# A change to a kernel

A Trainium2 kernel in raw Bass. Each change is traced through the code before it is run; then its result is given, and at the end why.

## The inputs

From the reference program:

~~~python
kernel_name = 'mk_adj_ffn_d1_adj_r2_2ec9cd'
~~~

The reference program's inputs, by name, type and shape:

~~~text
x: float32 [4096, 128]
adj: int32 [4096, 4096]
L0_gnn_inlayer2: float32 [4096, 128]
L0_gnn_W: float32 [128, 128]
L0_gnn_b: float32 [128]
L0_gnn_w1: float32 [128]
L0_gnn_b1: float32 [1]
L0_gnn_w2: float32 [128]
L0_gnn_b2: float32 [1]
L0_ffn_gate_w: float32 [128, 8]
L0_ffn_gate_b: float32 [8]
L0_ffn_W1: float32 [8, 128, 256]
L0_ffn_b1: float32 [8, 256]
L0_ffn_W2: float32 [8, 256, 128]
L0_ffn_b2: float32 [8, 128]
~~~

## The kernel

This version passes the check below. Parts that the changes do not touch are left out, as marked.

~~~python
from contextlib import ExitStack
import concourse.bass as bass
from concourse import mybir
P = 128
ALU = mybir.AluOpType
ACT = mybir.ActivationFunctionType
F32 = mybir.dt.float32
F16 = mybir.dt.float16
U8 = mybir.dt.uint8
U32 = mybir.dt.uint32
I32 = mybir.dt.int32
AX_X = mybir.AxisListType.X
RMAX = bass.bass_isa.ReduceOp.max
SLOPE = 0.01
STEEP = 1.0 - SLOPE
LN_EPS = 1e-5
X_SCALE = 1024.0
W_SCALE = 256.0
C_SCALE = 64.0
def gnn_moe_kernel(nc, x, adj, in2, gnn_w, gnn_b, gnn_w1, gnn_b1, gnn_w2, gnn_b2,
                   gate_w, gate_b, W1, b1, W2, b2, shares, out):
    N, D = x.shape
    E, _, H = W1.shape
    NK = N // P
    ST = 512
    NS = N // ST
    TS = ST // P
    Q = 4
    QJ = N // Q
    NB = QJ // P
    PR = 64
    NP = ST // PR
    PS_ = PR // 32
    SLOTS = 4
    CR = 4
    FC = H // P
    LAG = 3
    assert D == P and NS % 2 == 0 and E % 4 == 0 and FC == 2 and NP == 2 * SLOTS
    with ExitStack() as ctx:
        def sb(name, shape, dt=F32):
            return ctx.enter_context(nc.sbuf_tensor(name, shape, dt))
        def sem(name):
            return ctx.enter_context(nc.semaphore(name))
        bank = ctx.enter_context(nc.psum_tensor("bank", [P, 8, 512], F32))
        stage = sb("stage", [P, SLOTS, PS_, QJ], I32)
        maskT = sb("maskT", [P, 2, ST // 32, NB, 32, 4], U8)
        mask = sb("mask", [P, 2, PS_, QJ], U8)
        g_row = sb("g_row", [P, N])
        Y = sb("Y", [P, NK, D])
        x2 = sb("x2", [P, NK, D])
        share1 = sb("share1", [P, N])
        share2 = sb("share2", [P, N])
        share3 = sb("share3", [P, N])
        c = sb("c", [P, CR, ST])
        w1h = sb("w1h", [P, E, H], F16)
        w1l = sb("w1l", [P, E, H], F16)
        w2h = sb("w2h", [P, E * FC, D], F16)
        w2l = sb("w2l", [P, E * FC, D], F16)
        in2_j = share1[:, :].rearrange("p (k d) -> p k d", d=D)
        xin = in2_j
# ... lines 61 to 78 left out
        all_max = sb("all_max", [P, 3])
        tmp = sb("tmp", [P, 8])
        bias_g = sb("bias_g", [P, 1])
        bias_r = sb("bias_r", [P, 1])
# ... lines 83 to 98 left out
        empty = sb("empty", [P, ST], F16)
        all_h = sb("all_h", [P, D + 1], F16)
        all_l = sb("all_l", [P, D + 1], F16)
        rinv = sb("rinv", [P, TS])
        st2 = sb("st2", [P, TS, 6])
        mv2 = sb("mv2", [P, TS, 2])
        sd2 = sb("sd2", [P, TS])
        warm = sb("warm", [P, 1])
        rs2 = sb("rs2", [P, TS])
        xn2 = sb("xn2", [P, TS, D])
        xs = sb("xs", [P, TS, D])
        xown = sb("xown", [P, TS, D])
        gate_sb = sb("gate_sb", [P, E])
        gateb_sb = sb("gateb_sb", [P, E])
        order = sb("order", [P, E])
        b1_sb = sb("b1_sb", [E * FC, P])
        b1T = sb("b1T", [P, E * FC])
        b2_sb = sb("b2_sb", [2 * E, D])
        b2h = sb("b2h", [2 * E, D], F16)
        b2l = sb("b2l", [2 * E, D], F16)
        stage32 = stage[:].rearrange("p a b c -> p (a b c)").bitcast(F32)
        h = stage32[:, 0:2 * FC * ST].rearrange("p (r f t) -> p r f t", r=2, f=FC)
        hw = stage32[:, 2 * FC * ST:4 * FC * ST].rearrange("p (r f t) -> p r f t", r=2, f=FC)
        at32 = maskT[:].rearrange("p a b c d e -> p (a b c d e)").bitcast(F32)
        HR = 4
        hh = at32[:, 0:HR * FC * ST // 2].bitcast(F16).rearrange("p (r f t) -> p r f t", r=HR, f=FC)
        hl = at32[:, HR * FC * ST // 2:HR * FC * ST].bitcast(F16).rearrange("p (r f t) -> p r f t", r=HR, f=FC)
        gr = share1[:, :]
        lg = gr[:, 0:256].rearrange("p (n e) -> p n e", e=E)
        pr = gr[:, 256:512].rearrange("p (n e) -> p n e", e=E)
        code = gr[:, 512:768].rearrange("p (n e) -> p n e", e=E)
        sel1 = gr[:, 768:1024].rearrange("p (n e) -> p n e", e=E)
        sel2 = gr[:, 1024:1280].rearrange("p (n e) -> p n e", e=E)
        rowv = gr[:, 1280:1280 + 4 * NK].rearrange("p (v n) -> p v n", v=4)
        cwT = gr[0:2 * E, 1664:1664 + N // 2].bitcast(F16)
        cwR = gr[:, 3712:3712 + 3 * P].rearrange("p (b t) -> p b t", b=3)
        wb = share3[:, :].rearrange("p (e t) -> p e t", e=E)
        cw16 = gr[:, 1408:1408 + NK * E].bitcast(F16).rearrange("p (n e) -> p n e", e=2 * E)
        y_sb = c[:, 0, :]
        out_sb = c[:, 1, :].rearrange("p (t d) -> p t d", d=D)
        prod1, prod2 = Y, x2
        w_rep = c[:, 2, 0:2 * P].rearrange("p (v d) -> p v d", v=2)
        b_rep = c[:, 2, 2 * P:3 * P]
        G = c[:, 3, 0:2 * D].rearrange("p (v d) -> p v d", v=2)
        small_in = sem("small_in")
        late_in = sem("late_in")
        in2_in = [sem(f"in2_in{i}") for i in range(2)]
        xj_in = sem("xj_in")
        xn_in = sem("xn_in")
# ... lines 148 to 185 left out
        n_ready = sem("n_ready")
        post_step = sem("post_step")
        empty_ready = sem("empty_ready")
        mv2_ready = sem("mv2_ready")
# ... lines 190 to 222 left out
        out_free = sem("out_free")
        def need(eng, s, v):
            if not (isinstance(v, int) and v <= 0):
                eng.wait_ge(s, v)
        def by_chunk(t):
            return t.rearrange("(q b a e) d -> q a b e d", q=Q, b=NB, a=32, e=4)
# ... lines 229 to 232 left out
        ROWS = (1, 2, 5, 6, 7, 0)
        CONV_POOL, CONV_DVE = (0,), (1, 2, 3, 6)
        AHEAD = 8
        ROUTE = ((0, NK - 2 * TS, 0), (NK - 2 * TS, NK, 1))
        BA = (3, 6, 0)
        GROUPS = ((0, 16), (16, NK - 2 * TS), (NK - 2 * TS, NK))
        block = ctx.enter_context(nc.Block())
        @block.sync
        def _(sp):
            half = NB // 2
            def load_adj(s, p):
                need(sp, conv_done, s * NP + p - SLOTS + 1)
                for q in range(Q):
                    sp.dma_start(stage[32 * q:32 * q + 32, p % SLOTS], adj_v[s * NP + p, q]).then_inc(adj_in[p % SLOTS], 16)
            for b in (0, half):
                for q in range(Q):
                    sp.dma_start(dst_k(in2_j, q)[:, b:b + half],
                                 by_chunk(in2)[q].rearrange("a b e d -> a b (e d)")[:, b:b + half]).then_inc(in2_in[b // half], 16)
            load_adj(0, 0)
            for q in range(Q):
                sp.dma_start(dst_k(x_j, q), by_chunk(x)[q].rearrange("a b e d -> a b (e d)")).then_inc(xj_in, 16)
            for p in range(1, NP):
                load_adj(0, p)
            for p in range(SLOTS):
                load_adj(1, p)
            sp.wait_ge(f2_made, 2)
            sp.dma_start(x2[:], x.rearrange("(n p) d -> p n d", p=P)).then_inc(xn_in, 16)
            for p in range(SLOTS, NP):
                load_adj(1, p)
            for p in range(SLOTS):
                load_adj(2, p)
            sp.wait_ge(y_rows, NK + 1)
            sp.wait_ge(xin_made, 1)
            sp.dma_start(w1raw, W1.rearrange("e d f -> d e f")).then_inc(w_in, 16)
            sp.dma_start(w2raw, W2.rearrange("e (c f) d -> f (e c) d", c=FC)).then_inc(w_in, 16)
            for p in range(SLOTS, NP):
                load_adj(2, p)
            with sp.Fori(3, NS) as s:
                for p in range(NP):
                    load_adj(s, p)
            def share_out(g):
                n0, n1 = GROUPS[g]
                sp.wait_ge(cwr_copied, g + 1)
                sp.dma_start(shares.rearrange("e (n p) -> n e p", p=P)[n0:n1],
                             cwR[0:(n1 - n0) * E, g]).then_inc(shares_out, 16)
            def share_in(st, half):
                es = slice(half * E // 2, (half + 1) * E // 2)
                src = shares[es, bass.ds(st * ST, ST)].rearrange("(a e) t -> a e t", a=1).to_broadcast([P, E // 2, ST])
                sp.dma_start(wb[:, es], src).then_inc(wb_in[half], 16)
            def store(st):
                sp.wait_ge(out_added, st + 1)
                sp.dma_start(out_v[st], out_sb).then_inc(out_free, 16)
            def next_shares(st, half):
                sp.wait_ge(hw_done, (st - 1) * E + (half + 1) * E // 2)
                share_in(st, half)
            sp.wait_ge(wsplit, 2)
            share_out(0)
            share_out(1)
            sp.wait_ge(shares_out, 32)
            share_in(0, 0)
            share_in(0, 1)
            next_shares(1, 0)
            next_shares(1, 1)
            next_shares(2, 0)
            store(0)
            next_shares(2, 1)
            share_out(2)
            sp.wait_ge(shares_out, 48)
            with sp.Fori(3, NS) as st:
                next_shares(st, 0)
                store(st - 2)
                next_shares(st, 1)
            store(NS - 2)
            store(NS - 1)
            sp.wait_ge(out_free, 16 * NS + 1)
        @block.gpsimd
        def _(pool):
            pool.memset(ident[:], 0.0).then_inc(pool_step, 1)
            pool.memset(all_rows[:, D:D + 1], float(N))
            for e in range(E):
                pool.memset(order[:, e:e + 1], float(E - e))
            pool.wait_ge(pool_step, 1)
            pool.affine_select(out=ident[:], in_=ident[:], compare_op=ALU.not_equal, fill=1.0, base=0,
                               pattern=[[-1, P]], channel_multiplier=1).then_inc(pool_step, 1)
            pool.wait_ge(pool_step, 2)
            pool.tensor_copy(ident16[:], ident[:])
            pool.tensor_copy(back[:, 0:D - 1], ident[:, 0:D - 1])
            pool.tensor_scalar(back[:, D - 1:D], ident[:, D - 1:D], -1.0, None, ALU.add)
            pool.tensor_copy(back[:, D:D + 1], ident[:, D - 1:D]).then_inc(pool_step, 1)
            pool.wait_ge(pool_step, 3)
            pool.drain().then_inc(pool_const, 1)
            pool.wait_ge(g_copied, 1)
            for n in range(2):
# ... lines 326 to 329 left out
            for p in CONV_POOL:
                pool.wait_ge(adj_in[p % SLOTS], 64 * (p // SLOTS + 1))
                pool.tensor_scalar(mask[:, p % 2], stage[:, p % SLOTS], 0.0, None, ALU.is_gt).then_inc(conv_done, 1)
            pool.wait_ge(pmax_ready, 1)
            pool.partition_all_reduce(all_max[:], part_max[:], P, RMAX).then_inc(amax_ready, 1)
# ... lines 335 to 350 left out
            def split(n, raw, hi, lo):
                pool.wait_ge(w_in, 32)
                pool.tensor_scalar(raw, raw, W_SCALE, None, ALU.mult).then_inc(w_step, 1)
                pool.wait_ge(w_step, 2 * n + 1)
                pool.tensor_copy(hi, raw).then_inc(w_step, 1)
                pool.wait_ge(w_step, 2 * n + 2)
                pool.tensor_tensor(lo, raw, hi, ALU.subtract).then_inc(wsplit, 1)
            def post(s):
                own = x2[:, bass.ds(s * TS, TS), :]
                pool.tensor_copy(xown[:], own)
                pool.drain()
                pool.wait_ge(att_ready, s + 1)
                pool.tensor_tensor(xs[:], xn2[:], xown[:], ALU.add).then_inc(xs_ready, 1)
                pool.tensor_tensor(own, xn2[:], xown[:], ALU.add).then_inc(x2_kept, 1)
                pool.drain()
# ... lines 366 to 369 left out
            split(1, w2raw, w2h[:], w2l[:])
            with pool.Fori(2, NS - 1) as s:
                post(s)
            pool.wait_ge(xs_ready, NS)
            pool.tensor_copy(x2[:, (NS - 1) * TS:NS * TS, :], xs[:]).then_inc(x2_kept, 1)
        @block.scalar
        def _(act):
# ... lines 377 to 384 left out
            for n, (dst, src) in enumerate(small):
                if len(src.shape) == 3:
                    src = src.rearrange("p a e -> p (a e)")
                act.dma_start(dst, src).then_inc(small_in if n < 4 else late_in, 16)
            def convert(s, p):
                act.wait_ge(adj_in[p % SLOTS], 64 * (s * 2 + p // SLOTS + 1))
                need(act, turned, s * NP + p - 1)
                act.activation(mask[:, p % 2], stage[:, p % SLOTS], ACT.Sigmoid, bias=sig_bias[:],
                               scale=1000.0).then_inc(conv_done, 1)
# ... lines 394 to 411 left out
            def post_a(s, par):
                act.wait_ge(c_used, s * NK + NK)
                act.activation(oT[:], bank[:, par, :], ACT.Copy).then_inc(oT_copied, 1)
            def post_b(s):
                act.wait_ge(rinv_ready, s + 1)
                for t in range(TS):
                    ins = act.activation(xn2[:, t], sums[:, t // 2, t % 2, 0:D], ACT.Copy, scale=rinv[:, t:t + 1])
                ins.then_inc(att_ready, 1)
            def post_std(s):
                act.wait_ge(mv2_ready, s + 1)
                act.activation(sd2[:], mv2[:, :, 1], ACT.Sqrt, bias=eps[:]).then_inc(sd2_ready, 1)
            def post_c(s):
                if not (isinstance(s, int) and s == NS - 1):
                    act.wait_ge(x2_kept, s + 1)
                act.wait_ge(nmr_ready, s + 1)
                for t in range(TS):
                    ins = act.activation(xn2[:, t], xs[:, t], ACT.Identity, bias=nmr[:, t:t + 1], scale=rs2[:, t:t + 1])
                ins.then_inc(xn2_ready, 1)
            def post_d(s):
                act.wait_ge(xt_ready, s + 1)
                act.activation(xh[:, bass.ds(s * ST, ST)], bank[:, 5, :], ACT.Copy, scale=X_SCALE).then_inc(xh_ready, 1)
            def route_exp(n0, n1, r):
                act.wait_ge(lgd_ready, r + 1)
                act.activation(pr[:, n0:n1], lg[:, n0:n1], ACT.Exp).then_inc(pr_ready, 1)
            def route_copy(n0, n1, r):
                for g in (2,) if r else (0, 1):
                    rows = (GROUPS[g][1] - GROUPS[g][0]) * E
                    act.wait_ge(cwr_ready, 3 if r else 2)
                    act.activation(cwR[0:rows, g], bank[0:rows, 4, P * g:P * g + P], ACT.Copy).then_inc(cwr_copied, 1)
                for n in range(n0, n1, 8):
                    m = min(8, n1 - n)
                    src = bank[0:2 * E, 7 if r else BA[n // 8], 0:m * P // 2].bitcast(F16)
                    act.wait_ge(cwt_ready, n // 8 + 1)
                    act.activation(cwT[:, P * n:P * (n + m)], src, ACT.Copy).then_inc(cwt_copied, 1)
            def supertile(s, par, first=False, last=False):
                for p in range(NP):
                    if first:
                        for k in range(AHEAD + 4 * p, min(AHEAD + 4 * p + 4, NK)):
                            act.activation(Y[:, k, 0:D - 1], x_j[:, k, 0:D - 1], ACT.Identity, bias=nmru[:, k:k + 1],
                                           scale=ru[:, k:k + 1]).then_inc(y_rows, 1)
                    if not last:
                        convert(s + 1, p)
                    if p == 0 and not first:
                        post_a(s - 1, 1 - par)
                    if last and p == 0:
                        route_exp(*ROUTE[0])
                    if p == 2 and not first:
                        post_b(s - 1)
                    if p == 3 and not first:
                        post_std(s - 1)
                    if p == 4 and not first:
                        post_c(s - 1)
                    if p == 5 and not first:
                        post_d(s - 1)
            for p in range(NP):
                if p not in CONV_DVE + CONV_POOL:
                    act.wait_ge(conv_done, p)
                    convert(0, p)
            act.wait_ge(y_rows, AHEAD + 1)
            supertile(0, 0, first=True)
            with act.Fori(0, NS // 2 - 1) as i:
                supertile(i * 2 + 1, 1)
                supertile(i * 2 + 2, 0)
            supertile(NS - 1, 1, last=True)
            route_copy(*ROUTE[0])
            act.activation(warm[:], eps[:], ACT.Gelu)
            post_a(NS - 1, 1)
            def gelu(j, e):
                for f in range(FC):
                    act.wait_ge(h_ready, FC * j + f + 1)
                    if f == 0:
                        need(act, hw_done, j - 1)
                    act.activation(h[:, e % 2, f], bank[:, 2 * ((e + 1) % 2) + f, :], ACT.Gelu,
                                   bias=b1T[:, FC * e + f:FC * e + f + 1],
                                   scale=1.0 / (X_SCALE * W_SCALE)).then_inc(gelu_done, 1)
            def high(j, e):
                act.wait_ge(hw_done, j + 1)
                need(act, ffn2_done, j + 1 - HR)
                act.activation(hh[:, e % HR], hw[:, e % 2], ACT.Copy).then_inc(hh_done, 1)
            def copy_y(st):
                act.wait_ge(ffn2_done, (st + 1) * E)
                act.activation(y_sb, bank[:, 6, :], ACT.Copy, scale=1.0 / (C_SCALE * W_SCALE)).then_inc(y_copied, 1)
            def experts(st, first=False, second=False):
                for e in range(E):
                    if e == LAG and not first:
                        copy_y(st - 1)
                    gelu(st * E + e, e)
                    if e or not first:
                        high(st * E + e - 1, (e - 1) % E)
                    if first and e == 3:
                        post_std(NS - 1)
                    if first and e == 4:
                        post_c(NS - 1)
                    if first and e == 5:
                        post_d(NS - 1)
                    if second and e == 1:
                        route_exp(*ROUTE[1])
                    if second and e == 6:
                        route_copy(*ROUTE[1])
            experts(0, first=True)
            experts(1, second=True)
            with act.Fori(2, NS) as st:
                experts(st)
            high(NS * E - 1, E - 1)
            copy_y(NS - 1)
        @block.vector
        def _(dve):
            steps = [0, 0]
            def link(ins):
                steps[0] += 1
                ins.then_inc(dve_step, 1)
                dve.wait_ge(dve_step, steps[0])
            dve.memset(ones[:], 1.0)
            dve.memset(sig_bias[:], -500.0)
            link(dve.memset(eps[:], LN_EPS))
            dve.drain().then_inc(dve_const, 1)
            dve.wait_ge(small_in, 64)
            B1 = 5 * NK // 8
            dve.tensor_scalar(w_rep[:, 0], ones[:], w_col[:, 0:1], None, ALU.mult)
            dve.tensor_scalar(w_rep[:, 1], ones[:], w_col[:, 1:2], None, ALU.mult)
            dve.tensor_scalar(b_rep, ones[:], b_col[:], None, ALU.mult).then_inc(brep_done, 1)
            dve.wait_ge(gc_done, 1)
            dve.tensor_copy(G, bank[:, 4, 0:2 * D].rearrange("p (v d) -> p v d", v=2)).then_inc(g_copied, 1)
            dve.wait_ge(g_copied, 1)
            for n in range(2):
                part = slice(n * NK // 2, (n + 1) * NK // 2)
# ... lines 538 to 545 left out
            def turn(s, p, par):
                dve.wait_ge(conv_done, s * NP + p + 1)
                dve.transpose(at32v[:, par, PS_ * p:PS_ * p + PS_, :].rearrange("p s w -> p (s w)"),
                              mask32[:, p % 2]).then_inc(turned, 1)
            def convert(p):
                dve.wait_ge(adj_in[p % SLOTS], 64 * (p // SLOTS + 1))
                need(dve, turned, p - 1)
                dve.wait_ge(conv_done, p)
                dve.tensor_scalar(mask[:, p % 2], stage[:, p % SLOTS], 0.0, None, ALU.is_gt).then_inc(conv_done, 1)
            def stats(k0, k1):
                for k in range(k0, k1):
                    ins = dve.bn_stats(st1[:, k], x_j[:, k])
                return ins
# ... lines 559 to 561 left out
            dve.wait_ge(f2_made, 2)
            link(dve.tensor_scalar(nf2[:], f2_col[:], -1.0, None, ALU.mult))
            dve.tensor_reduce(part_max[:, 0:1], f1_col[:], AX_X, ALU.max)
            dve.tensor_reduce(part_max[:, 1:2], f2_col[:], AX_X, ALU.max)
# ... lines 566 to 569 left out
            tt = lambda o, a, b, op: dve.tensor_tensor(o, a, b, op)
            link(tt(tmp[:, 0:1], c12[:, 0:1], c12[:, 1:2], ALU.add))
            tt(tmp[:, 1:2], tmp[:, 0:1], F2, ALU.add)
            link(tt(tmp[:, 2:3], F2, NF2, ALU.add))
            link(tt(tmp[:, 3:4], tmp[:, 1:2], F1, ALU.add))
            link(tt(tmp[:, 4:5], tmp[:, 3:4], tmp[:, 2:3], ALU.max))
            link(dve.tensor_scalar(tmp[:, 5:6], tmp[:, 4:5], STEEP, None, ALU.mult))
            dve.scalar_tensor_tensor(bias_g[:], tmp[:, 1:2], STEEP, tmp[:, 5:6], ALU.mult, ALU.subtract)
            dve.scalar_tensor_tensor(bias_r[:], F2, STEEP, tmp[:, 5:6], ALU.mult, ALU.subtract)
            dve.tensor_scalar(bias_u[:], F2, -1.0, None, ALU.mult).then_inc(bias_ready, 1)
            link(stats(B1, NK))
            for k in range(NK):
# ... lines 582 to 596 left out
            def row_chunk(k):
                dve.tensor_scalar(Y[:, k, 0:D - 1], x_j[:, k, 0:D - 1], mv1[:, k, 0:1], ru[:, k:k + 1],
                                  ALU.subtract, ALU.mult).then_inc(y_rows, 1)
# ... lines 600 to 605 left out
            POST = 3
            def post_0(s):
                dve.wait_ge(oT_copied, s + 1)
                dve.tensor_scalar(empty[:], oT[:], 0.0, None, ALU.is_equal).then_inc(empty_ready, 1)
            def post_a(s):
                dve.wait_ge(n_ready, s + 1)
                dve.reciprocal(rinv[:].rearrange("p (b t) -> p b t", b=2), sums[:, :, :, D]).then_inc(rinv_ready, 1)
            def post_sum(s):
                dve.wait_ge(rinv_ready, s + 1)
                for t in range(TS):
                    ins = dve.scalar_tensor_tensor(xs[:, t], sums[:, t // 2, t % 2, 0:D], rinv[:, t:t + 1],
                                                   x2[:, s * TS + t], ALU.mult, ALU.add)
                ins.then_inc(xs_ready, 1)
            def post_b(s, n):
                if n == 0:
                    dve.wait_ge(xs_ready, s + 1)
                    for t in range(TS):
                        ins = dve.bn_stats(st2[:, t], xs[:, t])
                    ins.then_inc(post_step, 1)
                if n == 1:
                    for t in range(TS):
                        ins = dve.bn_aggr(mv2[:, t], st2[:, t])
                    ins.then_inc(mv2_ready, 1)
                if n == 2:
                    dve.wait_ge(sd2_ready, s + 1)
                    dve.reciprocal(rs2[:], sd2[:]).then_inc(post_step, 1)
                if n == 3:
                    dve.scalar_tensor_tensor(nmr[:], mv2[:, :, 0], -1.0, rs2[:], ALU.mult, ALU.mult).then_inc(nmr_ready, 1)
            def post_c(s):
                cols = bass.ds(s * ST, ST)
                dve.wait_ge(xh_ready, s + 1)
                dve.scalar_tensor_tensor(xl[:, cols], bank[:, 5, :], X_SCALE, xh[:, cols], ALU.mult,
                                         ALU.subtract).then_inc(xl_ready, 1)
            def post_d(s):
                halves = bank[:, 7, 0:2 * TS * E].rearrange("p (t v e) -> p t v e", v=2, e=E)
                dve.wait_ge(lgp_ready, s + 1)
                dve.scalar_tensor_tensor(lgl[:], halves[:, :, 1], 1.0 / (X_SCALE * W_SCALE),
                                         gateb_sb[:].unsqueeze(1).to_broadcast([P, TS, E]),
                                         ALU.mult, ALU.add).then_inc(post_step, 1)
                dve.wait_ge(post_step, s * POST + POST)
                dve.scalar_tensor_tensor(lg[:, bass.ds(s * TS, TS), :], halves[:, :, 0], 1.0 / (X_SCALE * W_SCALE),
                                         lgl[:], ALU.mult, ALU.add).then_inc(lg_kept, 1)
            def route_a(n0, n1, r):
                dve.wait_ge(lg_kept, NS - 2 * (1 - r))
                L = lg[:, n0:n1, :]
                link(dve.tensor_reduce(rowv[:, 0, n0:n1], L, AX_X, ALU.max))
                tt(L, L, rowv[:, 0, n0:n1].unsqueeze(2).to_broadcast([P, n1 - n0, E]), ALU.subtract).then_inc(lgd_ready, 1)
            def route_b(n0, n1, r):
                L, Pr, code_, s1, s2 = (t[:, n0:n1, :] for t in (lg, pr, code, sel1, sel2))
                row = lambda v: rowv[:, v, n0:n1]
                tok = lambda v: row(v).unsqueeze(2).to_broadcast([P, n1 - n0, E])
                def mark(ins):
                    steps[0] += 1
                    ins.then_inc(dve_step, 1)
                    return steps[0]
                dve.wait_ge(pr_ready, r + 1)
                dve.tensor_reduce(row(1), Pr, AX_X, ALU.add)
                done = mark(dve.tensor_reduce(row(2), Pr, AX_X, ALU.max))
                for chosen, t in ((s1, Pr), (s2, L)):
                    yield
                    dve.wait_ge(dve_step, done)
                    done = mark(tt(code_, t, tok(2), ALU.is_equal))
                    yield
                    dve.wait_ge(dve_step, done)
                    done = mark(tt(code_, code_, order[:].unsqueeze(1).to_broadcast([P, n1 - n0, E]), ALU.mult))
                    yield
                    dve.wait_ge(dve_step, done)
                    done = mark(dve.tensor_reduce(row(3), code_, AX_X, ALU.max))
                    yield
                    dve.wait_ge(dve_step, done)
                    done = mark(tt(chosen, code_, tok(3), ALU.is_equal))
                    if chosen is s1:
                        yield
                        dve.wait_ge(dve_step, done)
                        done = mark(dve.scalar_tensor_tensor(L, s1, -2.0, Pr, ALU.mult, ALU.add))
                        yield
                        dve.wait_ge(dve_step, done)
                        done = mark(dve.tensor_reduce(row(2), L, AX_X, ALU.max))
                yield
                dve.wait_ge(dve_step, done)
                dve.reciprocal(row(0), row(1))
                done = mark(tt(s1, s1, s2, ALU.add))
                yield
                dve.wait_ge(dve_step, done)
                done = mark(tt(Pr, Pr, s1, ALU.mult))
                yield
                dve.wait_ge(dve_step, done)
                done = mark(dve.scalar_tensor_tensor(Pr, Pr, C_SCALE, tok(0), ALU.mult, ALU.mult))
                yield
                dve.wait_ge(dve_step, done)
                done = mark(dve.tensor_copy(cw16[:, n0:n1, 0:E], Pr))
                yield
                dve.wait_ge(dve_step, done)
                tt(cw16[:, n0:n1, E:2 * E], Pr, cw16[:, n0:n1, 0:E], ALU.subtract).then_inc(cw_ready, 1)
            ROUTE_STEPS = 16
            BN = (12, 13, 17, 18)
            def supertile(s, par, first=False, last=False):
                router = route_b(*ROUTE[0])
                for k in range(NK):
                    if k == 0:
# ... lines 706 to 708 left out
                    need(dve, c_used, s * NK + k - CR + 1)
                    if not first and k in (BN[1], BN[3]):
                        dve.wait_ge(post_step, (s - 1) * POST + (1 if k == BN[1] else 2))
                    dve.scalar_tensor_tensor(
                        c[:, k % CR].rearrange("p (s i) -> p s i", i=32),
                        g_row[:, bass.ds(s * ST, ST)].rearrange("p (s i) -> p s i", i=32), r_col[:, k:k + 1],
                        at[:, par, :, k // 4, k % 4, :], ALU.max, ALU.mult).then_inc(c_ready, 1)
                    if k % 4 == 3 and not last:
                        turn(s + 1, k // 4, 1 - par)
                    if not first and k == 5:
                        post_0(s - 1)
                    if not first and k == 8:
                        post_a(s - 1)
                    if not first and k in BN:
                        post_b(s - 1, BN.index(k))
                    if not first and k == 25:
                        post_c(s - 1)
                    if not first and k == 30:
                        post_d(s - 1)
                    if first and k == 16:
                        dve.wait_ge(late_in, 16 * 7)
                        link(dve.tensor_scalar(gate_hl[:, 0:E], gate_sb[:], W_SCALE, None, ALU.mult))
                        dve.scalar_tensor_tensor(gate_hl[:, E:2 * E], gate_sb[:], W_SCALE, gate_hl[:, 0:E], ALU.mult,
                                                 ALU.subtract).then_inc(gate_split, 1)
                        link(dve.tensor_scalar(b2h[:], b2_sb[:], W_SCALE, None, ALU.mult))
                        dve.scalar_tensor_tensor(b2l[:], b2_sb[:], W_SCALE, b2h[:], ALU.mult,
                                                 ALU.subtract).then_inc(b2_split, 1)
                    if last and k == 3:
                        route_a(*ROUTE[0])
                    if last and 9 <= k < 9 + ROUTE_STEPS:
                        next(router, None)
                    if first and k == NK - 2:
                        dve.wait_ge(S_ready, 1)
                        dve.wait_ge(xn_in, 16)
                        link(dve.tensor_copy(all_rows[:, 0:D], bank[:, 3, 0:D]))
                        link(dve.tensor_scalar(all_rows[:], all_rows[:], ident[:, D - 1:D], None, ALU.mult))
                        link(dve.tensor_copy(all_h[:], all_rows[:]))
                        dve.tensor_tensor(all_l[:], all_rows[:], all_h[:], ALU.subtract).then_inc(all_ready, 1)
            supertile(0, 0, first=True)
            with dve.Fori(0, NS // 2 - 1) as i:
                supertile(i * 2 + 1, 1)
                supertile(i * 2 + 2, 0)
            supertile(NS - 1, 1, last=True)
            def weigh(j, e, st):
                dve.wait_ge(gelu_done, FC * (j + 1))
                if e % (E // 2) == 0:
                    dve.wait_ge(wb_in[e // (E // 2)], 16 * (st + 1))
                need(dve, hl_done, j - 1)
                dve.tensor_tensor(hw[:, e % 2], h[:, e % 2], wb[:, e].unsqueeze(1).to_broadcast([P, FC, ST]),
                                  ALU.mult).then_inc(hw_done, 1)
            def low(j, e):
                dve.wait_ge(hh_done, j + 1)
                need(dve, ffn2_done, j + 1 - HR)
                dve.tensor_tensor(hl[:, e % HR], hw[:, e % 2], hh[:, e % HR], ALU.subtract).then_inc(hl_done, 1)
            def add_out(st):
                dve.wait_ge(yt_ready, st + 1)
                dve.wait_ge(out_free, st * 16 + 1)
                dve.tensor_tensor(out_sb, bank[:, 5, :].rearrange("p (t d) -> p t d", d=D),
                                  x2[:, bass.ds(st * TS, TS), :], ALU.add).then_inc(out_added, 1)
            def experts(st, first=False, second=False):
                router = route_b(*ROUTE[1])
                for e in range(E):
                    if first and e == 0:
                        post_0(NS - 1)
                    if first and e == 1:
                        post_a(NS - 1)
                        post_sum(NS - 1)
                    weigh(st * E + e, e, st)
                    if e or not first:
                        low(st * E + e - 1, (e - 1) % E)
                    if e == LAG + 1 and not first:
                        add_out(st - 1)
                    if first and e in (2, 3):
                        for n in (0, 1) if e == 2 else (2, 3):
                            if n in (1, 3):
                                dve.wait_ge(post_step, (NS - 1) * POST + (n + 1) // 2)
                            post_b(NS - 1, n)
                    if first and e == 5:
                        post_c(NS - 1)
                    if first and e == 7:
                        post_d(NS - 1)
                        dve.wait_ge(x2_kept, NS)
                    if second and e == 0:
                        route_a(*ROUTE[1])
                    if second and 1 <= e < 5:
                        for _ in range(ROUTE_STEPS // 4):
                            next(router, None)
            dve.memset(tmp[:, 7:8], 0.0).then_inc(out_free, 1)
            experts(0, first=True)
            experts(1, second=True)
            with dve.Fori(2, NS) as st:
                experts(st)
            low(NS * E - 1, E - 1)
            add_out(NS - 1)
        @block.tensor
        def _(pe):
            mm = pe.matmul
            pe.wait_ge(brep_done, 1)
            for v in range(2):
                mm(bank[:, 4, D * v:D * v + D], w_rep[:, v], W_sb[:], start=True, stop=True)
            mm(bank[:, 4, 2 * D:2 * D + 2], b_rep, w_col[:], start=True, stop=True).then_inc(gc_done, 1)
            pe.wait_ge(pool_const, 1)
            pe.wait_ge(late_in, 16 * 7)
            pe.transpose(bank[:, 3, 0:E * FC], b1_sb[:], ident[0:E * FC, 0:E * FC]).then_inc(b1_ready, 1)
            for b in range(NB):
                pe.wait_ge(f1_made, 1 if b < NB // 2 else 2)
                need(pe, grow_ready, b - len(ROWS) + 1)
                for e in range(4):
                    k = 4 * b + e
                    ins = mm(bank[:, ROWS[b % len(ROWS)], P * e:P * e + P], f1_col[:, k:k + 1].to_broadcast([P, P]),
                             ident[:], start=True, stop=True)
                ins.then_inc(f1row_ready, 1)
            def post_a(s):
                pe.wait_ge(oT_copied, s + 1)
                for t in range(TS):
                    mm(sums[:, t // 2, t % 2, 0:D + 1], oT[:, P * t:P * t + P], back[:, 0:D + 1], start=True, stop=False)
                    if t == 0:
                        pe.wait_ge(empty_ready, s + 1)
                    mm(sums[:, t // 2, t % 2, 0:D + 1], empty[:, P * t:P * t + P], all_h[:], start=False, stop=False)
                    ins = mm(sums[:, t // 2, t % 2, 0:D + 1], empty[:, P * t:P * t + P], all_l[:], start=False, stop=True)
                ins.then_inc(n_ready, 1)
            def post_b(s):
                pe.wait_ge(xn2_ready, s + 1)
                for t in range(TS):
                    ins = pe.transpose(bank[:, 5, P * t:P * t + P], xn2[:, t], ident[:])
                ins.then_inc(xt_ready, 1)
            def post_c(s):
                pe.wait_ge(xl_ready, s + 1)
                for t in range(TS):
                    toks = bass.ds(s * ST + P * t, P)
                    dst = bank[:, 7, 2 * E * t:2 * E * t + 2 * E]
                    mm(dst, xh[:, toks], gate_hl[:], start=True, stop=False)
                    ins = mm(dst[:, 0:E], xl[:, toks], gate_hl[:, 0:E], start=False, stop=True)
                ins.then_inc(lgp_ready, 1)
            def route(n0, n1, r):
                pe.wait_ge(cw_ready, r + 1)
                for g in (2,) if r else (0, 1):
                    a, b = GROUPS[g]
                    pe.transpose(bank[0:(b - a) * E, 4, P * g:P * g + P],
                                 pr[:, a:b, :].rearrange("p n e -> p (n e)"), ident[:]).then_inc(cwr_ready, 1)
                for n in range(n0, n1, 8):
                    m = min(8, n1 - n)
                    dst = bank[0:2 * E, 7 if r else BA[n // 8], :].bitcast(F16)
                    for t in range(m):
                        ins = pe.transpose(dst[:, P * t:P * t + P], cw16[:, n + t], ident16[:])
                    ins.then_inc(cwt_ready, 1)
            def supertile(s, par, first=False, last=False):
                for k in range(NK):
                    if first:
# ... lines 858 to 860 left out
                    if first and k == NK - 8:
                        pe.wait_ge(xin_sum, 1)
                        pe.wait_ge(gate_split, 1)
                        mm(bank[:, 3, 0:D], ones[:], xin[:, 0], start=True, stop=True).then_inc(S_ready, 1)
                    if not first and k == 4:
                        post_a(s - 1)
                    if not first and k == 19:
                        post_b(s - 1)
                    if not first and k == 24:
                        post_c(s - 1)
                    if last and k == 25:
                        route(*ROUTE[0])
            pe.wait_ge(b1_copied, 1)
            pe.wait_ge(grow_ready, NB)
            supertile(0, 0, first=True)
            pe.wait_ge(all_ready, 1)
            with pe.Fori(0, NS // 2 - 1) as i:
                supertile(i * 2 + 1, 1)
                supertile(i * 2 + 2, 0)
            supertile(NS - 1, 1, last=True)
            pe.wait_ge(wsplit, 2)
            pe.wait_ge(b2_split, 1)
            def ffn1(j, e, st):
                cols = bass.ds(st * ST, ST)
                need(pe, gelu_done, FC * (j - 1))
                for f in range(FC):
                    wh, wl = w1h[:, e, P * f:P * f + P], w1l[:, e, P * f:P * f + P]
                    dst = bank[:, 2 * ((e + 1) % 2) + f, :]
                    mm(dst, wh, xh[:, cols], start=True, stop=False)
                    mm(dst, wh, xl[:, cols], start=False, stop=False)
                    mm(dst, wl, xh[:, cols], start=False, stop=True).then_inc(h_ready, 1)
            def ffn2(j, e, st):
                dst = bank[:, 6, :]
                if e == 0:
                    need(pe, y_copied, st)
                pe.wait_ge(hl_done, j + 1)
                for f in range(FC):
                    wh, wl, r = w2h[:, FC * e + f], w2l[:, FC * e + f], e % HR
                    mm(dst, wh, hh[:, r, f], start=(e == 0 and f == 0), stop=False)
                    mm(dst, wh, hl[:, r, f], start=False, stop=False)
                    ins = mm(dst, wl, hh[:, r, f], start=False, stop=(e == E - 1 and f == FC - 1))
                ins.then_inc(ffn2_done, 1)
                if e == 0:
                    cols = bass.ds(st * ST, ST)
                    mm(dst, b2h[:], cwT[:, cols], start=False, stop=False)
                    mm(dst, b2l[:], cwT[:, cols], start=False, stop=False)
            def turn_y(st):
                pe.wait_ge(y_copied, st + 1)
                for t in range(TS):
                    ins = pe.transpose(bank[:, 5, P * t:P * t + P], y_sb[:, P * t:P * t + P], ident[:])
                ins.then_inc(yt_ready, 1)
            def experts(st, first=False, second=False):
                for e in range(E):
                    if first and e == 0:
                        pe.wait_ge(cwt_copied, len(BA))
                    if first and e == 1:
                        post_a(NS - 1)
                    ffn1(st * E + e, e, st)
                    if e >= LAG:
                        ffn2(st * E + e - LAG, e - LAG, st)
                    elif not first:
                        ffn2(st * E + e - LAG, e - LAG + E, st - 1)
                    if e == LAG and not first:
                        turn_y(st - 1)
                    if first and e == 5:
                        post_b(NS - 1)
                    if first and e == 6:
                        post_c(NS - 1)
                    if second and e == 5:
                        route(*ROUTE[1])
            experts(0, first=True)
            experts(1, second=True)
            with pe.Fori(2, NS) as st:
                experts(st)
            for e in range(E - LAG, E):
                ffn2((NS - 1) * E + e, e, NS - 1)
            turn_y(NS - 1)
_INS = ["x", "adj", "L0_gnn_inlayer2", "L0_gnn_W", "L0_gnn_b", "L0_gnn_w1", "L0_gnn_b1", "L0_gnn_w2", "L0_gnn_b2",
        "L0_ffn_gate_w", "L0_ffn_gate_b", "L0_ffn_W1", "L0_ffn_b1", "L0_ffn_W2", "L0_ffn_b2"]
def kernel(**inputs):
    import numpy as np
    import concourse.bacc as bacc
    from concourse.bass_utils import run_bass_kernel_spmd
    nc = bacc.Bacc("TRN2", target_bir_lowering=False, num_devices=1)
    arrays, args = {}, []
    for name in _INS:
        a = np.ascontiguousarray(inputs[name])
        arrays[f"in_{name}"] = a
        args.append(nc.dram_tensor(f"in_{name}", a.shape, mybir.dt.from_np(a.dtype), kind="ExternalInput").ap())
    shares = nc.dram_tensor("shares", (inputs["L0_ffn_W1"].shape[0], inputs["x"].shape[0]), F32, kind="Internal").ap()
    out = nc.dram_tensor("out", inputs["x"].shape, F32, kind="ExternalOutput").ap()
    gnn_moe_kernel(nc, *args, shares, out)
    r = run_bass_kernel_spmd(nc, [arrays], core_ids=[0])
    return r.results[0]["out"]
~~~

## The check

Each version is built for the chip and then run in the instruction-level simulator with its race detector on. The run must end, and the outputs must be finite and agree with the reference within bounds. A version can fail by a data race, a semaphore race, a deadlock, NaN or inf, wrong values, a read of memory that it has not written, or a refusal by the build. The simulator fills memory that was never written with NaN and refuses most reads of bytes that still belong to an earlier tile. The race detector takes semaphore waits and drains, with what follows from them, as order. Queue order serves between TensorE's matmuls and transposes, except in the row-tile case below; on another engine it does not order a compute instruction's write after an earlier compute instruction's read, whatever the distance. It also counts as data races, when nothing orders them, two engines on one PSUM bank and 32-partition quadrant, reads included; two matmuls from different row tiles of one tiling mode into one bank and quadrant; and two Pool instructions in which different Q7 cores both read or both write the same 16 partitions, the cores being counted from each operand's start partition. A wait on an engine's compute instruction covers its earlier compute instructions. Most reads of SBUF or PSUM bytes last written under another tensor's name are refused, padding included.

## Change 1, to the kernel above

~~~diff
--- before.py
+++ after.py
@@ -33,6 +33,7 @@
     PS_ = PR // 32
     SLOTS = 4
     CR = 4
+    PEELED = 3
     FC = H // P
     LAG = 3
     assert D == P and NS % 2 == 0 and E % 4 == 0 and FC == 2 and NP == 2 * SLOTS
@@ -120,7 +121,7 @@
         h = stage32[:, 0:2 * FC * ST].rearrange("p (r f t) -> p r f t", r=2, f=FC)
         hw = stage32[:, 2 * FC * ST:4 * FC * ST].rearrange("p (r f t) -> p r f t", r=2, f=FC)
         at32 = maskT[:].rearrange("p a b c d e -> p (a b c d e)").bitcast(F32)
-        HR = 4
+        HR = 8
         hh = at32[:, 0:HR * FC * ST // 2].bitcast(F16).rearrange("p (r f t) -> p r f t", r=HR, f=FC)
         hl = at32[:, HR * FC * ST // 2:HR * FC * ST].bitcast(F16).rearrange("p (r f t) -> p r f t", r=HR, f=FC)
         gr = share1[:, :]
@@ -296,9 +297,12 @@
             next_shares(2, 0)
             store(0)
             next_shares(2, 1)
+            next_shares(3, 0)
+            store(1)
+            next_shares(3, 1)
             share_out(2)
             sp.wait_ge(shares_out, 48)
-            with sp.Fori(3, NS) as st:
+            with sp.Fori(4, NS) as st:
                 next_shares(st, 0)
                 store(st - 2)
                 next_shares(st, 1)
@@ -491,26 +495,27 @@
             def copy_y(st):
                 act.wait_ge(ffn2_done, (st + 1) * E)
                 act.activation(y_sb, bank[:, 6, :], ACT.Copy, scale=1.0 / (C_SCALE * W_SCALE)).then_inc(y_copied, 1)
-            def experts(st, first=False, second=False):
+            def experts(st):
                 for e in range(E):
-                    if e == LAG and not first:
+                    now = (st, e) if isinstance(st, int) else None
+                    if e == LAG and not (now and st == 0):
                         copy_y(st - 1)
                     gelu(st * E + e, e)
-                    if e or not first:
+                    if now != (0, 0):
                         high(st * E + e - 1, (e - 1) % E)
-                    if first and e == 3:
+                    if now == (0, 5):
                         post_std(NS - 1)
-                    if first and e == 4:
+                    if now == (0, 7):
                         post_c(NS - 1)
-                    if first and e == 5:
+                    if now == (1, 1):
                         post_d(NS - 1)
-                    if second and e == 1:
+                    if now == (1, 6):
                         route_exp(*ROUTE[1])
-                    if second and e == 6:
+                    if now == (2, 6):
                         route_copy(*ROUTE[1])
-            experts(0, first=True)
-            experts(1, second=True)
-            with act.Fori(2, NS) as st:
+            for st in range(PEELED):
+                experts(st)
+            with act.Fori(PEELED, NS) as st:
                 experts(st)
             high(NS * E - 1, E - 1)
             copy_y(NS - 1)
@@ -765,38 +770,43 @@
                 dve.wait_ge(out_free, st * 16 + 1)
                 dve.tensor_tensor(out_sb, bank[:, 5, :].rearrange("p (t d) -> p t d", d=D),
                                   x2[:, bass.ds(st * TS, TS), :], ALU.add).then_inc(out_added, 1)
-            def experts(st, first=False, second=False):
-                router = route_b(*ROUTE[1])
+            dve.memset(tmp[:, 7:8], 0.0).then_inc(out_free, 1)
+            router = route_b(*ROUTE[1])
+            def experts(st):
                 for e in range(E):
-                    if first and e == 0:
+                    now = (st, e) if isinstance(st, int) else None
+                    if now == (0, 0):
                         post_0(NS - 1)
-                    if first and e == 1:
+                    if now == (0, 1):
                         post_a(NS - 1)
                         post_sum(NS - 1)
                     weigh(st * E + e, e, st)
-                    if e or not first:
+                    if now != (0, 0):
                         low(st * E + e - 1, (e - 1) % E)
-                    if e == LAG + 1 and not first:
+                    if e == LAG + 1 and not (now and st == 0):
                         add_out(st - 1)
-                    if first and e in (2, 3):
-                        for n in (0, 1) if e == 2 else (2, 3):
-                            if n in (1, 3):
-                                dve.wait_ge(post_step, (NS - 1) * POST + (n + 1) // 2)
-                            post_b(NS - 1, n)
-                    if first and e == 5:
+                    if now == (0, 3):
+                        post_b(NS - 1, 0)
+                    if now == (0, 4):
+                        dve.wait_ge(post_step, (NS - 1) * POST + 1)
+                        post_b(NS - 1, 1)
+                    if now == (0, 6):
+                        post_b(NS - 1, 2)
+                        dve.wait_ge(post_step, (NS - 1) * POST + 2)
+                        post_b(NS - 1, 3)
+                    if now == (1, 2):
                         post_c(NS - 1)
-                    if first and e == 7:
+                    if now == (1, 4):
                         post_d(NS - 1)
                         dve.wait_ge(x2_kept, NS)
-                    if second and e == 0:
+                    if now == (1, 5):
                         route_a(*ROUTE[1])
-                    if second and 1 <= e < 5:
+                    if now and (1, 7) <= now <= (2, 4):
                         for _ in range(ROUTE_STEPS // 4):
                             next(router, None)
-            dve.memset(tmp[:, 7:8], 0.0).then_inc(out_free, 1)
-            experts(0, first=True)
-            experts(1, second=True)
-            with dve.Fori(2, NS) as st:
+            for st in range(PEELED):
+                experts(st)
+            with dve.Fori(PEELED, NS) as st:
                 experts(st)
             low(NS * E - 1, E - 1)
             add_out(NS - 1)
@@ -909,28 +919,29 @@
                 for t in range(TS):
                     ins = pe.transpose(bank[:, 5, P * t:P * t + P], y_sb[:, P * t:P * t + P], ident[:])
                 ins.then_inc(yt_ready, 1)
-            def experts(st, first=False, second=False):
+            def experts(st):
                 for e in range(E):
-                    if first and e == 0:
+                    now = (st, e) if isinstance(st, int) else None
+                    if now == (0, 0):
                         pe.wait_ge(cwt_copied, len(BA))
-                    if first and e == 1:
+                    if now == (0, 1):
                         post_a(NS - 1)
                     ffn1(st * E + e, e, st)
                     if e >= LAG:
                         ffn2(st * E + e - LAG, e - LAG, st)
-                    elif not first:
+                    elif not (now and st == 0):
                         ffn2(st * E + e - LAG, e - LAG + E, st - 1)
-                    if e == LAG and not first:
+                    if now == (1, 0):
+                        post_b(NS - 1)
+                    if now == (1, 3):
+                        post_c(NS - 1)
+                    if e == LAG and not (now and st == 0):
                         turn_y(st - 1)
-                    if first and e == 5:
-                        post_b(NS - 1)
-                    if first and e == 6:
-                        post_c(NS - 1)
-                    if second and e == 5:
+                    if now == (2, 5):
                         route(*ROUTE[1])
-            experts(0, first=True)
-            experts(1, second=True)
-            with pe.Fori(2, NS) as st:
+            for st in range(PEELED):
+                experts(st)
+            with pe.Fori(PEELED, NS) as st:
                 experts(st)
             for e in range(E - LAG, E):
                 ffn2((NS - 1) * E + e, e, NS - 1)
~~~

### Trace

1. The hunks, in order.
- Constants: `PEELED = 3` is new.
- Views: `HR` goes from 4 to 8, so `hh` and `hl` cover more of `maskT`.
- SP: `next_shares(3, 0)`, `store(1)` and `next_shares(3, 1)` come out of the loop, ahead of `share_out(2)`. The loop starts at 4.
- ACT `experts`: `now` pairs; `post_std` at (0,5), `post_c` (0,7), `post_d` (1,1), `route_exp` (1,6), `route_copy` (2,6).
- DVE `experts`: one shared `router`; `post_b` at (0,3), (0,4), (0,6); `post_c` (1,2); `post_d` and the `x2_kept` wait (1,4); `route_a` (1,5); router from (1,7).
- PE `experts`: `post_b` at (1,0), bank 5; `post_c` (1,3), bank 7, before `turn_y`; `route` (2,5), banks 4 and 7.

2. Sizes. `cw16` starts at 1408 = 1280 + 4·NK, so NK = 32, N = 4096, NS = 8. `lg` has 256 = NK·E columns, so E = 8. `maskT` holds 2·16·8·32·4 = 32768 bytes per partition, or 8192 fp32 words. With HR = 8, `hh` takes words 0 to 4095 and `hl` takes 4096 to 8191, each 8192 halves = 8·2·512. The fit is exact and the tensor name is unchanged.

3. Does `hl` now overwrite a mask still being read? Words 4096 to 8191 are the par = 1 half, read by DVE in `supertile(NS - 1, 1, last=True)`. The first write is `low(0)` at (0,1). Before it, DVE ran `post_0(7)`, which waits `oT_copied` 8. ACT raised that after `act.wait_ge(c_used, s * NK + NK)` = 256, and PE needs every c before its last use. Part of the PE supertile is left out, but its `c_used` count is the one that ACT already relies on to read the finished bank. So the reads end before the write through semaphores, not through queue order. For `hh` in half 0, `high(0)` waits `hw_done` 1, raised after the same `post_0`; half 0 was last read in supertile 6. This is closed.

4. Ring reuse. `high(j)` and `low(j)` wait `ffn2_done` j+1-8. Job 8 waits for 1, meaning that ffn2 of job 0 is complete; it read slot 0, and job 8 also uses slot 0. Job 7 has value 0, so `need` skips it. A middle job, 27, waits 20, for job 19 on slot 3, the same slot. Job 63 waits 56, for job 55, slot 7. `ffn2` picks `e % HR` with the job's own e, the same slot. Its trailing b2 matmuls at e = 0 read only `cwT`, so signalling before them frees nothing early.

5. The `now` logic. Inside `Fori`, st is not an int and `now` is None: `now != (0, 0)` is true and `not (now and st == 0)` is true, so the loop runs the full steady body. At st = 0, `high` and `low` are skipped only at e = 0, and `copy_y`, `add_out`, `turn_y` and the ffn2 of the previous supertile are skipped throughout. This equals the old behaviour.

6. The normalisation chain for s = 7. DVE (0,3): `bn_stats`, `post_step` 22. DVE (0,4): waits (7·3+1) = 22, then `bn_aggr`, `mv2_ready` 8. ACT (0,5): `post_std`. DVE (0,6): waits `sd2_ready` 8, reciprocal gives `post_step` 23, waits 23, then nmr. ACT (0,7): waits `nmr_ready` 8, writes xn2. Can this cycle? `weigh(6)` needs `gelu_done` 14 from ACT (0,6), behind `post_std`, which needs only DVE (0,4). `gelu(7)` needs `hw_done` 6, from `weigh(5)`. Each wait points to an earlier slot, or to work in the same slot that does not wait back.

7. Bank 5. PE (1,0) runs `post_b` after ffn1(8) and ffn2(5); it waits `xn2_ready` 8 from ACT (0,7). ACT (1,1) reads bank 5 after `xt_ready`; DVE (1,2) reads it after `xh_ready`. PE (1,3) then runs `post_c`, waiting `xl_ready` 8, and only afterwards `turn_y(0)` writes bank 5. Could the transpose of y strike a reader? `xl_ready` 8 follows both reads, so no. The Trainium skill's PSUM page makes same-bank access by two engines in one quadrant at once a collision: with `turn_y` first, and no wait for `xl_ready` 8 ahead of it, the two uses could clash. `add_out(0)` reads at (1,4), and `turn_y(1)` at (2,3) follows `hl_done` waits raised later by DVE.

8. Progress around (1,3). ffn2(8) waits `y_copied` 1, from ACT (1,3) `copy_y(0)`, which waits `ffn2_done` 8; ffn2(7) runs at PE (1,2). ACT gets to (1,3) past `post_d`, which needs PE (1,0). DVE (1,4): `weigh(12)`, `low(11)`, `add_out(0)` on `yt_ready` 1, then `post_d` on `lgp_ready` 8 from PE (1,3). `post_step` becomes 24 = 7·3+3. No cycle.

9. The wait `dve.wait_ge(x2_kept, NS)` formerly came at (0,7), before `add_out(0)`; now it comes after it. Does `add_out(0)` race with Pool's write of x2 chunks 0 to 3? ACT `post_c(s)` for s < 7 waits `x2_kept` s+1. So ACT has seen 7 before it finishes `post_c(6)`, and DVE takes order from ACT through `xh_ready` 8 at (1,2). Pool's last copy touches chunks 28 to 31 only, read by `add_out(7)` at the end, after the moved wait. Closed.

10. Routing. `route_a` at (1,5) waits `lg_kept` 8, raised at (1,4). ACT `route_exp` at (1,6) waits `lgd_ready` 2. DVE (1,7) starts the generator on `pr_ready` 2. Its segments: 6 yields with s1, 4 with s2, 5 later, so 16 segments. The window (1,7) to (2,4) gives 6·4 = 24 calls; 16 finish at (2,2), and the extra `next(router, None)` calls do nothing. `steps[0]` stays static, since no advance happens in a `Fori`. PE (2,5) waits `cw_ready` 2; ACT (2,6) waits `cwr_ready` 3 and `cwt_ready` 4. Bank 7 was last read by DVE `post_d`, before `cw_ready`.

11. Late `cwT`. Columns for st = 6 and 7 are copied at ACT (2,6). PE reads them first in ffn2 of st = 6, after `y_copied` 6, a later ACT increment, which covers the copy.

12. SP order. `next_shares(3,0)` waits `hw_done` 20 (DVE (2,3)); `store(1)` waits `out_added` 2 (DVE (2,4)); `next_shares(3,1)` waits 24 (DVE (2,7)). Could `share_out(2)` be stuck? It waits `cwr_copied` 3 from ACT (2,6), which needs nothing from SP past st = 2. Had those three calls stayed behind `share_out(2)`, stores would only be later. Then st = 4: `next_shares(4,0)` at 28, `store(2)`, 32; st = 7 stores 5; then 6 and 7. `add_out(2)` waits `out_free` 33, met by `store(1)`; total 129 = 16·8+1. Group 2 holds chunks 24 to 31, first read for st = 6, after `shares_out` 48.

13. Weighing. No order, count or slot was found broken. The riskiest new access is `hl` in the second mask half, closed by `dve.wait_ge(oT_copied, s + 1)` in `post_0(NS - 1)`; next is bank 5, closed by `pe.wait_ge(xl_ready, s + 1)`. The forecast is that it passes.

Verdict before the run: it passes the check (chance of passing: 88 in 100).

### Result

The version passed the check.

## Why change 1 passed

A near version deadlocked:

~~~text
DeadlockException: Deadlock detected!
simulate(): machine quiescent with 43 timeline(s) still parked — deadlock:
  core 0 I-1000: parked on SemWait { wait: SyncWait { sync_type: semaphore, id: 178, ant_name: Some("hw_done"), wait_mode: sem_ge_imm, wait_value: Some(14), wait_reg: None }, receive_overhead_ns: 4 }
  core 0 I-2172: parked on SemWait { wait: SyncWait { sync_type: semaphore, id: 185, ant_name: Some("out_free"), wait_mode: sem_ge_imm, wait_value: Some(1), wait_reg: None }, receive_overhead_ns: 7 }
[cut]
~~~

From that version to this one:

~~~diff
--- before.py
+++ after.py
@@ -771,4 +771,5 @@
                 dve.tensor_tensor(out_sb, bank[:, 5, :].rearrange("p (t d) -> p t d", d=D),
                                   x2[:, bass.ds(st * TS, TS), :], ALU.add).then_inc(out_added, 1)
+            dve.memset(tmp[:, 7:8], 0.0).then_inc(out_free, 1)
             router = route_b(*ROUTE[1])
             def experts(st):
~~~

The easiest place to break was the moved line `dve.memset(tmp[:, 7:8], 0.0).then_inc(out_free, 1)`. The change deletes it below `experts` and puts it back above `router = route_b(*ROUTE[1])`.

Rule, from the code: `add_out(st)` waits `out_free` at st·16 + 1, while `store(st)` adds 16 only after `out_added` reaches st + 1. The first wait, for 1, can be met only by the memset. With it, `add_out(0)` starts at 1, `store(0)` gives 17 and `store(1)` gives 33, ending at 129 = 16·8 + 1.

The near version lacks that line. Its message shows I-2172 parked on `out_free` >= 1, which is likely `add_out(0)` on DVE at (1,4). `weigh(12)` had run by then, so `hw_done` stands at 13. I-1000, parked on `hw_done` >= 14, is likely ACT's `high(13)` at (1,6), which waits j + 1 = 14; `weigh(13)` lies behind the parked DVE instruction. Both parked values agree with this.

The other moved work holds as well: `post_c` precedes `turn_y` on PE, behind `pe.wait_ge(xl_ready, s + 1)`, and ring job j waits `ffn2_done` j - 7.

On a chip. No chip run of this version is shown, and a pass in the simulator leaves that open.

The trace in hindsight. Step 12 comes closest to deciding it: its 129 = 16·8 + 1 includes the memset's increment. But the trace never quotes that line, step 1 omits its move, and step 8 lists `add_out(0)` with `yt_ready` without its `out_free` >= 1 wait.

Step 4 is false where it says the b2 matmuls "read only `cwT`": they also read `b2h` and `b2l`. Neither lies in the ring, so the conclusion stands.

The other counts recompute: 16 segments against 24 calls, `post_step` 22 to 24, shares at 20, 24, 28 and 32.

Steps 3 and 9 lean on partly unseen PE and Pool lines. The pass settles, for the simulator, the doubts over the second mask half, bank 5 and the later `x2_kept` wait.

To carry over. When a change rewrites a block around a counted semaphore, check that the priming increment survives: the first consumer's offset wait, here 1, must be met before the store that waits on that consumer can add its own.
